# A change to a kernel

A Trainium2 kernel in raw Bass. Each change is traced through the code before it is run; then its result is given, and at the end why.

## The inputs

From the reference program:

~~~python
kernel_name = 'mk_seq_postln_d1_jaxref_r8_f0c93c'
~~~

The reference program's inputs, by name, type and shape:

~~~text
L0_attn_x: float32 [8, 512, 256]
L0_attn_Wq: float32 [16, 256, 16]
L0_attn_bq: float32 [16, 16]
L0_attn_Wk: float32 [16, 256, 16]
L0_attn_bk: float32 [16, 16]
L0_attn_Wv: float32 [16, 256, 16]
L0_attn_bv: float32 [16, 16]
L0_attn_Wo: float32 [256, 256]
L0_attn_bo: float32 [256]
L0_ffn_gate_w: float32 [256, 768]
L0_ffn_up_w: float32 [256, 768]
L0_ffn_down_w: float32 [768, 256]
L0_ffn_gate_scale: float32 [768]
L0_ffn_up_scale: float32 [768]
L0_ffn_down_scale: float32 [256]
~~~

## The kernel

This version passes the check below. Parts that the changes do not touch are left out, as marked.

~~~python
import concourse.bass as bass
from concourse import mybir
from concourse.alu_op_type import AluOpType as ALU
from contextlib import ExitStack
F32 = mybir.dt.float32
F32R = mybir.dt.float32r
BF16 = mybir.dt.bfloat16
FP8 = mybir.dt.float8e4
ACT = mybir.ActivationFunctionType
AX = mybir.AxisListType
def layer(nc, x, xT_in, wq, bq, wk, bk, wv, bv, wo, bo, gate_w, up_w, down_w, gate_s, up_s, down_s, out):
    B, T, C = x.shape
    D = 16
    H = C // D
    HG = 4
    G = H // HG
    P = 128
    TB = T // P
    KC = C // P
    I = gate_w.shape[1]
    IC = I // P
    SCALE = float(D) ** -0.5
    EPS = 1e-5
    NP = 6
    RM, RP = 2, 2 + NP * D
    MG = 5
    RA = RP + -(-P // MG)
    R0 = RP // 32 * 32
    HW = 32
    NCONST = 2
    NLATE = 5
    CONSTS = 8 + 2 * MG
    QC = KC * I // 4
    NQ = 3 * KC * I // QC
    QW = 8 * NQ // 3
    W = B * G
    NU = 10
    NM = 6
    q_scratch = nc.dram_tensor("q_scratch", (H * D, NP, T), BF16, kind="Internal").ap()
    k_scratch = nc.dram_tensor("k_scratch", (H * D, NP, T), BF16, kind="Internal").ap()
    m_scratch = nc.dram_tensor("m_scratch", (G, TB, RM, HG, P), BF16, kind="Internal").ap()
    ctx = ExitStack()
    with ctx:
        def sb(name, shape, dt=F32):
            return ctx.enter_context(nc.sbuf_tensor(name, shape, dt))
        def sem(name):
            return ctx.enter_context(nc.semaphore(name))
        ident = sb("ident", [P, P])
        ident_bf = sb("ident_bf", [P, P], BF16)
        half = sb("half", [P, TB])
# ... lines 51 to 53 left out
        s_gate, s_up = sb("s_gate", [P, IC]), sb("s_up", [P, IC])
        w_gate, w_up = sb("w_gate", [P, KC, I], F32R), sb("w_up", [P, KC, I], F32R)
        w_down = sb("w_down", [P, IC, C], F32R)
# ... lines 57 to 66 left out
        moments2 = sb("moments2", [P, TB, 2])
        veps2, rstd2 = sb("veps2", [P, TB]), sb("rstd2", [P, TB])
# ... lines 69 to 75 left out
        def carve(cols, dt=F32):
            return place[0].enter_context(nc.sbuf_tensor(next(names), [P, cols], dt))[:, :]
# ... lines 78 to 95 left out
        hT_h, hT_l = (carve(2 * KC * T, F32R).rearrange("p (z k t) -> p z k t", z=2, k=KC) for _ in range(2))
        sgate = carve(3 * T).rearrange("p (z t) -> p z t", z=3)
        f_full = carve(3 * T).rearrange("p (z t) -> p z t", z=3)
        f_h, f_l = (carve(2 * IC * T, F32R).rearrange("p (z k t) -> p z k t", z=2, k=IC) for _ in range(2))
        ps = ctx.enter_context(nc.psum_tensor("ps", [P, 8, T], F32))
        MX, TM, YB, MB = 2, 5, 6, 7
        max_bf = ps[:, TM, :].bitcast(BF16)
        row_halves = [ps[0:RM, bank, :].bitcast(BF16) for bank in (0, YB)]
        GATE, UP, DOWN = (2, 3, 0), (4, 5, 1), 6
        LAST = (6, 7, 2, 4)
        resid_v = resid[:, :].rearrange("p (n b c) -> p n b c", n=B, b=TB)
        means_v = means[:, :].rearrange("p (n b) -> p n b", n=B)
        rstd_v = rstd[:, :].rearrange("p (n b) -> p n b", n=B)
        q_in, k_in, bias_in = sem("q_in"), sem("k_in"), sem("bias_in")
        const_in, late_in = sem("const_in"), sem("late_in")
        warm_ready, act_warmed, zeros_loaded = sem("warm_ready"), sem("act_warmed"), sem("zeros_loaded")
        pool_const = sem("pool_const")
        mask_filled, mask_filled_late = sem("mask_filled"), sem("mask_filled_late")
        dve_const = sem("dve_const")
# ... lines 115 to 132 left out
        yT_out = sem("yT_out")
# ... lines 134 to 136 left out
        o_full, o_out = sem("o_full"), sem("o_out")
# ... lines 138 to 141 left out
        hhi_ready, hlo_ready = sem("hhi_ready"), sem("hlo_ready")
        gu_full, sg_ready, f_ready = sem("gu_full"), sem("sg_ready"), sem("f_ready")
        fhi_ready, flo_ready = sem("fhi_ready"), sem("flo_ready")
        down_full, down_out = sem("down_full"), sem("down_out")
        ysum_ready, veps2_ready, rstd2_ready = sem("ysum_ready"), sem("veps2_ready"), sem("rstd2_ready")
        st2_ready, mom2_ready, y_ready = sem("st2_ready"), sem("mom2_ready"), sem("y_ready")
        stored = sem("stored")
        def wait(eng, s, value):
            if value > 0:
                eng.wait_ge(s, value)
        ONES = 1.0019378662109375
        def fill_mask(eng, stack, rows, g):
            return eng.tensor_copy(stack[R0:RA, g:g + 2].rearrange("p g h (b t) -> p (g h b) t", b=TB),
                                   rows[R0:RA, :].unsqueeze(1).to_broadcast([RA - R0, 2 * HG * TB, P]))
        block = ctx.enter_context(nc.Block())
        MAXIMA = ((3, (0, 1)), (2, (0, 1)), (3, (2, 3)), (2, (2, 3)), (1, (0, 1, 2, 3)), (0, (0, 1, 2, 3)))
        def max_cols(u, h):
            i, heads = MAXIMA[u]
            at = (h - heads[0]) * (T if i > 1 else P * (i + 1))
            return MX + 2 * (u % 2) + at // T, at % T
        def prob_cols(j, h):
            return ((h, 0), (HG + h, 0), (2 * HG + h // 2, 2 * P * (h % 2)), (HG + h, 3 * P))[j]
        def groups_done(n, t):
            return NU * (G * n + 2 * t + 2)
        def attention_over(eng):
            for s, count in [(st_full, NU * W), (max_full, NM * W), (pv_done, 2 * W), (mT_full, W),
                             (late_in, 16 * NLATE)]:
                eng.wait_ge(s, count)
            for k in range(4):
                eng.wait_ge(part_stored[k], 48 * B)
                eng.wait_ge(lo_ready[k], B)
                eng.wait_ge(mrow_stored[k], 16 * (B if k else B - 1))
        @block.sync
        def _(sp):
# ... lines 176 to 190 left out
            def load_stack(n, g):
                t = g // 2
                if n:
                    sp.wait_ge(st_full, NU * (G * (n - 1) + g + 1))
                sp.wait_ge(part_stored[2 * t], (n + 1) * 48)
                sp.wait_ge(part_stored[2 * t + 1], (n + 1) * 48)
                rows = slice(64 * g, 64 * g + 64)
                sp.dma_start(q_st[RM:RP, g], q_scratch[rows].rearrange("(h d) a t -> (d a) h t", d=D)).then_inc(stack_loaded[g], 16)
                sp.dma_start(k_st[RM:RP, g], k_scratch[rows].rearrange("(h d) a t -> (d a) h t", d=D)).then_inc(stack_loaded[g], 16)
                if n:
                    sp.dma_start(q_st[0:RM, g], zero_rows[:, :].unsqueeze(1).to_broadcast([RM, HG, T])).then_inc(stack_loaded[g], 16)
            def store_mrow(n, g):
                sp.wait_ge(mT_out, n * G + g + 1)
                sp.dma_start(m_scratch[g].rearrange("i a h p -> (i a h) p"), mrow[0:TB * RM * HG, :]).then_inc(mrow_stored[g], 16)
            def load_mrow(n, g):
                sp.wait_ge(mrow_stored[g], (n + 1 if g else n) * 16)
                sp.dma_start(q_st[0:RM, g].rearrange("a h (i p) -> a h i p", i=TB),
                             m_scratch[g].rearrange("i a h p -> a h i p")).then_inc(mrow_loaded[g], 16)
            def load_xT(n):
                wait(sp, v_full, 2 * (n - 1))
                wait(sp, qk_full, 4 * (n - 1))
                sp.dma_start(xT[:, n % 2], xT_in[n]).then_inc(xT_loaded[n % 2], 16)
            def load_x(n):
                sp.dma_start(resid_v[:, n], x[n].rearrange("(b p) c -> p b c", p=P)).then_inc(x_loaded[n % 2], 16)
            def load_raw(m):
                w, q = ((gate_w, KC), (up_w, KC), (down_w, IC))[m]
                sp.dma_start(w_raw[m][:].rearrange("p (k n) -> p k n", k=q),
                             w.rearrange("(k p) n -> p k n", p=P)).then_inc(w_loaded[m], 16)
# ... lines 219 to 281 left out
        def _(pool):
            pool.memset(mask_q[:], 0.0).then_inc(pool_const, 1)
            pool.memset(mask_k[:], 0.0).then_inc(pool_const, 1)
            pool.memset(ident_bf[:], 0.0).then_inc(pool_const, 1)
            pool.memset(ident[:], 0.0).then_inc(pool_const, 1)
            pool.memset(half[:], -0.5).then_inc(pool_const, 1)
            done = [5]
            def refill(tile, fill, compare, base, pattern, channel):
                pool.wait_ge(pool_const, done[0])
                pool.affine_select(out=tile, in_=tile, compare_op=compare, fill=fill, base=base,
                                   pattern=pattern, channel_multiplier=channel).then_inc(pool_const, 1)
                done[0] += 1
# ... lines 294 to 300 left out
            assert done[0] == CONSTS
            pool.memset(k_st[0:RM, 2:G].rearrange("p g h t -> p (g h t)").bitcast(F32), ONES).then_inc(mask_filled_late, 1)
            def add_bias(n):
                pool.wait_ge(x_loaded[n % 2], (n // 2 + 1) * 16)
                if n == 0:
                    pool.wait_ge(late_in, 16 * NLATE)
                r = resid_v[:, n]
                pool.tensor_tensor(r, r, b_o[:].unsqueeze(1).to_broadcast([P, TB, C]), ALU.add).then_inc(xb_ready, 1)
            def lo_part(n, k):
                pool.wait_ge(mid_ready[k], n + 1)
                pool.tensor_tensor(part[:, k, 2, :], rest[:, k % 2, :], part[:, k, 1, :], ALU.subtract).then_inc(lo_ready[k], 1)
            def mask_units(w, first, last, blocks, pattern):
                pool.wait_ge(exp_done, NU * w + last + 1)
                pool.affine_select(out=blocks, in_=blocks, compare_op=ALU.is_ge, fill=0.0, base=0,
                                   pattern=[*pattern, [1, P]], channel_multiplier=-1).then_inc(masked, 1)
            def take_rstd(n):
                pool.wait_ge(veps_ready, n + 1)
                pool.tensor_tensor(rstd_v[:, n], veps[:], half[:], ALU.pow).then_inc(rstd_ready, 1)
            for n in range(B):
                for g in range(G):
# ... lines 321 to 325 left out
                        add_bias(n)
                    mask_units(w, 4, 7, probs[:, HG:2 * HG, 0:P], [[0, HG]])
                    mask_units(w, 4, 7, probs[:, HG:2 * HG, 3 * P:T], [[0, HG]])
                    mask_units(w, 8, 9, probs[:, 2 * HG:NU, :].rearrange("p u (v t) -> p (u v) t", v=2)[:, :, 0:P], [[0, HG]])
                    if split:
                        lo_part(n + 1, g + 1)
                    if g == 3 and n:
                        take_rstd(n - 1)
            attention_over(pool)
            def f_lo(n, par, ic):
                pool.wait_ge(fhi_ready, n * IC + ic + 1)
                pool.tensor_tensor(f_l[:, par, ic, :], f_full[:, ic % 3, :], f_h[:, par, ic, :].bitcast(F32),
                                   ALU.subtract).then_inc(flo_ready, 1)
            def take_rstd2(n):
                pool.wait_ge(veps2_ready, n + 1)
                pool.tensor_tensor(rstd2[:], veps2[:], half[:], ALU.pow).then_inc(rstd2_ready, 1)
            for ic in range(IC):
                f_lo(0, 0, ic)
                if ic == 4:
                    take_rstd(B - 1)
            for n in range(B):
                if n + 1 < B:
                    for ic in range(IC - 1):
                        f_lo(n + 1, 1 - n % 2, ic)
                take_rstd2(n)
                if n + 1 < B:
                    f_lo(n + 1, 1 - n % 2, IC - 1)
        @block.scalar
        def _(act):
            def hi_part(n, k, bank=MB):
                bias = (b_q if k % 2 == 0 else b_k)[:, k // 2:k // 2 + 1]
                wait(act, part_stored[k], n * 48)
                act.wait_ge(qk_full, n * 4 + k + 1)
                act.activation(part[:, k, 0, :], ps[:, bank, :], ACT.Identity, bias=bias).then_inc(hi_ready, 1)
            def mid_part(n, k, src=None):
                act.wait_ge(rest_ready, n * 4 + k + 1)
                act.activation(part[:, k, 1, :], rest[:, k % 2, :] if src is None else src, ACT.Copy).then_inc(mid_ready[k], 1)
            def empty_mT(w):
                act.wait_ge(mT_full, w + 1)
                v = w - 1
                wait(act, mrow_stored[v % G], (v // G + 1 if v % G else v // G) * 16)
                act.activation(mrow[0:TB * RM * HG, :], max_bf[0:TB * RM * HG, 0:P], ACT.Copy).then_inc(mT_out, 1)
            def empty_ynT(n, c, bank=TM):
                act.wait_ge(ynT_full, n * 2 + c + 1)
                wait(act, o_full, n * 2)
                act.activation(ynT[:, c, :], ps[:, bank, :], ACT.Copy).then_inc(ynT_out, 1)
            def exps(w, u):
                act.wait_ge(st_full, NU * w + u + 1)
                if u == 0:
                    wait(act, pv_done, 2 * (w - 1) + 1)
                if u == HG:
                    wait(act, pv_done, 2 * (w - 1) + 2)
                act.activation(probs[:, u, :], ps[:, u % 2, :], ACT.Exp, scale=SCALE).then_inc(exp_done, 1)
            def empty_y(w):
                act.wait_ge(pv_done, 2 * w + 2)
                wait(act, yt_full, w)
                act.activation(yT, ps[:, YB, :], ACT.Copy).then_inc(yT_out, 1)
            def h_hi(n, par, c, bank):
                act.wait_ge(t_full, n * 2 + c + 1)
                wait(act, gu_full, (n - 1) * IC)
                act.activation(hT_h[:, par, c, :], ps[:, bank, :], ACT.Copy).then_inc(hhi_ready, 1)
            act.dma_start(w_q[:], wq.rearrange("(k p) n -> p k n", p=P)).then_inc(q_in, 16)
            act.dma_start(w_k[:], wk.rearrange("(k p) n -> p k n", p=P)).then_inc(k_in, 16)
# ... lines 389 to 403 left out
            act.wait_ge(rows_full, 1)
            act.activation(q_st[0:RM, 0, 0:2, :].rearrange("a h t -> a (h t)"), row_halves[0], ACT.Copy).then_inc(mT_out, 1)
            for n in range(B):
                for g in range(G):
# ... lines 408 to 435 left out
                    exps(w, 9)
                    if g == 0 and n:
                        empty_ynT(n - 1, 1)
                    if g == 3:
                        empty_ynT(n, 0, MB if last_n else TM)
                    if split:
                        mid_part(n + 1, g + 1)
            empty_y(W - 1)
            attention_over(act)
            def silu(n, ic):
                act.wait_ge(gu_full, n * IC + ic + 1)
                wait(act, f_ready, n * IC + ic - 2)
                act.activation(sgate[:, ic % 3, :], ps[:, GATE[ic % 3], :], ACT.Silu, scale=s_gate[:, ic:ic + 1]).then_inc(sg_ready, 1)
            def f_hi(n, par, ic):
                act.wait_ge(f_ready, n * IC + ic + 1)
                wait(act, down_full, (n - 1) * 2)
                act.activation(f_h[:, par, ic, :], f_full[:, ic % 3, :], ACT.Copy).then_inc(fhi_ready, 1)
            for n in range(B):
                for ic in range(IC):
                    if n == 0 and ic == 2:
                        empty_ynT(B - 1, 1, MB)
                    if n > 0 and n + 1 < B and ic == 4:
                        for c in range(KC):
                            h_hi(n + 1, 1 - n % 2, c, DOWN + c)
                    silu(n, ic)
                    if ic:
                        f_hi(n, n % 2, ic - 1)
                f_hi(n, n % 2, IC - 1)
        @block.vector
        def _(dve):
            dve.memset(zero_rows[:], 0.0).then_inc(dve_const, 1)
            dve.memset(warm[:], 0.0).then_inc(warm_ready, 1)
            dve.memset(k_st[0:RM, 0:2].rearrange("p g h t -> p (g h t)").bitcast(F32), ONES).then_inc(dve_const, 1)
            dve.wait_ge(pool_const, 5 + MG)
            for g in (0, 2):
                fill_mask(dve, q_st, mask_q, g).then_inc(mask_filled, 1)
            def first_rest(k):
                dve.wait_ge(hi_ready, k + 1)
                dve.scalar_tensor_tensor(probs[:, k, :], ps[:, MX + k, :], (b_q, b_k)[k % 2][:, k // 2:k // 2 + 1],
                                         part[:, k, 0, :], ALU.add, ALU.subtract).then_inc(rest_ready, 1)
            def first_lo(k):
                dve.wait_ge(mid_ready[k], 1)
                dve.tensor_tensor(part[:, k, 2, :], probs[:, k, :], part[:, k, 1, :], ALU.subtract).then_inc(lo_ready[k], 1)
            def rest_part(n, k):
                if n > 1 or k > 1:
                    dve.wait_ge(lo_ready[(k + 2) % 4], n if k < 2 else n + 1)
                dve.wait_ge(hi_ready, n * 4 + k + 1)
                dve.scalar_tensor_tensor(rest[:, k % 2, :], ps[:, MB, :], (b_q, b_k)[k % 2][:, k // 2:k // 2 + 1],
                                         part[:, k, 0, :], ALU.add, ALU.subtract).then_inc(rest_ready, 1)
            def quantize(q):
                m, op = q // QW, q % QW
# ... lines 487 to 509 left out
            def first_step(w):
                return 3 * (w - 2) + 3 * max(w + 2 - W, 0)
            def take_max(w, u):
# ... lines 513 to 521 left out
                else:
                    src = ps[:, bank, :].rearrange("p (h t) -> p h t", h=HG)
                dve.tensor_reduce(nmax[:, i, heads[0]:heads[-1] + 1], src, AX.X, ALU.max, negate=True).then_inc(max_taken, 1)
            def split_max(w):
                dve.wait_ge(max_taken, NM * w + NM)
                wait(dve, mT_full, w)
                dve.tensor_copy(mpart[:, :, 0, :], nmax).then_inc(mhi_ready, 1)
                dve.wait_ge(mhi_ready, w + 1)
                dve.tensor_tensor(mpart[:, :, 1, :], nmax, mpart[:, :, 0, :], ALU.subtract).then_inc(mpart_ready, 1)
            def normalize_y(w):
                n, g = w // G, w % G
                y = ps[:, YB, :].rearrange("p (b h w) -> p b h w", b=TB, h=HG)
                dve.wait_ge(yt_full, w + 1)
                wait(dve, yn_ready, w)
                dve.reciprocal(rsum, y[:, :, :, D]).then_inc(sum_ready, 1)
                dve.wait_ge(sum_ready, w + 1)
                wait(dve, ynT_full, n * 2)
                dve.tensor_tensor(yn[:, :, HG * D * g:HG * D * (g + 1)].rearrange("p b (h d) -> p b h d", h=HG),
                                  y[:, :, :, 0:D], rsum.unsqueeze(3).to_broadcast([P, TB, HG, D]), ALU.mult).then_inc(yn_ready, 1)
            def empty_v(n, v, bank=MB):
                dve.wait_ge(v_full, n * 2 + v + 1)
                wait(dve, pv_done, 2 * G * (n - 1))
                dve.tensor_tensor(v_st[:, n % 2, 2 * v:2 * v + 2, :, 0:D],
                                  ps[:, bank, :].rearrange("p (b h d) -> p b h d", b=2, h=H),
                                  b_v[:].rearrange("p (h d) -> p h d", d=D).unsqueeze(1).to_broadcast([P, 2, H, D]),
                                  ALU.add).then_inc(v_out, 1)
            def empty_o(n, v):
                dve.wait_ge(o_full, n * 2 + v + 1)
                dve.wait_ge(xb_ready, n + 1)
                r = resid_v[:, n, 2 * v:2 * v + 2, :]
                dve.tensor_tensor(r, ps[:, MB, :].rearrange("p (b c) -> p b c", b=2), r, ALU.add).then_inc(o_out, 1)
            def take_stats(n, tb):
                dve.wait_ge(o_out, n * 2 + 2)
                if tb == 0:
                    wait(dve, mom_copied, n)
                dve.bn_stats(stats[:, tb, :], resid_v[:, n, tb, :]).then_inc(st1_ready, 1)
            def take_moments(n):
                dve.wait_ge(st1_ready, (n + 1) * TB)
                for tb in range(TB):
                    dve.bn_aggr(moments[:, tb, :], stats[:, tb, :]).then_inc(mom_ready, 1)
                wait(dve, rstd_ready, n)
                dve.wait_ge(mom_ready, (n + 1) * TB)
                dve.tensor_scalar(veps[:], moments[:, :, 1], EPS, None, ALU.add).then_inc(veps_ready, 1)
                dve.tensor_copy(means_v[:, n], moments[:, :, 0]).then_inc(mom_copied, 1)
            def norm_in(n):
                dve.wait_ge(rstd_ready, n + 1)
                dve.wait_ge(mom_copied, n + 1)
                for tb in range(TB):
                    r = resid_v[:, n, tb, :]
                    dve.tensor_scalar(r, r, means_v[:, n, tb:tb + 1], rstd_v[:, n, tb:tb + 1],
                                      ALU.subtract, ALU.mult).then_inc(h_ready, 1)
            def h_lo(n, par, c, bank):
                dve.wait_ge(hhi_ready, n * 2 + c + 1)
                dve.tensor_tensor(hT_l[:, par, c, :], ps[:, bank, :], hT_h[:, par, c, :].bitcast(F32), ALU.subtract).then_inc(hlo_ready, 1)
            for k in (0, 2):
                first_rest(k)
# ... lines 578 to 596 left out
            for n in range(B):
                for g in range(G):
# ... lines 599 to 640 left out
                    if more:
                        take_max(w + 2, 4)
                        take_max(w + 2, 5)
                        split_max(w + 2)
                    else:
                        for q in range(3):
                            quantize(first_step(w) + 3 + q)
                    if last_n and g == 1:
                        norm_in(0)
                        norm_in(1)
            normalize_y(W - 1)
            attention_over(dve)
            def fuse(n, ic):
                dve.wait_ge(sg_ready, n * IC + ic + 1)
                wait(dve, flo_ready, n * IC + ic - 2)
                dve.scalar_tensor_tensor(f_full[:, ic % 3, :], ps[:, UP[ic % 3], :], s_up[:, ic:ic + 1],
                                         sgate[:, ic % 3, :], ALU.mult, ALU.mult).then_inc(f_ready, 1)
            def sum_out(n, v):
                dve.wait_ge(down_full, n * 2 + v + 1)
                if v == 0:
                    wait(dve, y_ready, n * TB)
                y = y_sum[:, 2 * v:2 * v + 2]
                if n + 1 < B:
                    down_v = ps[:, DOWN + v, :].rearrange("p (b c) -> p b c", b=2)
                else:
                    down_v = ps[:, LAST[2 * v]:LAST[2 * v + 1] + 1:LAST[2 * v + 1] - LAST[2 * v], 0:C]
                dve.tensor_tensor(y, down_v,
                                  s_down[:].unsqueeze(1).to_broadcast([P, 2, C]), ALU.mult).then_inc(down_out, 1)
                dve.wait_ge(down_out, n * 2 + v + 1)
                dve.tensor_tensor(y, y, resid_v[:, n, 2 * v:2 * v + 2], ALU.add).then_inc(ysum_ready, 1)
            def out_stats(n, v):
                wait(dve, mom2_ready, n * TB)
                dve.wait_ge(ysum_ready, n * 2 + v + 1)
                for tb in (2 * v, 2 * v + 1):
                    dve.bn_stats(stats[:, tb, :], y_sum[:, tb, :]).then_inc(st2_ready, 1)
            def out_moments(n):
                dve.wait_ge(st2_ready, (n + 1) * TB)
                for tb in range(TB):
                    dve.bn_aggr(moments2[:, tb, :], stats[:, tb, :]).then_inc(mom2_ready, 1)
                dve.wait_ge(mom2_ready, (n + 1) * TB)
                dve.tensor_scalar(veps2[:], moments2[:, :, 1], EPS, None, ALU.add).then_inc(veps2_ready, 1)
            def norm_out(n):
                dve.wait_ge(rstd2_ready, n + 1)
                wait(dve, stored, n * 16)
                for tb in range(TB):
                    dve.tensor_scalar(y_out[:, tb, :], y_sum[:, tb, :], moments2[:, tb, 0:1], rstd2[:, tb:tb + 1],
                                      ALU.subtract, ALU.mult).then_inc(y_ready, 1)
            for ic in range(IC):
                fuse(0, ic)
                if ic in (2, 3):
                    empty_o(B - 1, ic - 2)
                if ic == 4:
                    for tb in range(TB):
                        take_stats(B - 1, tb)
                    take_moments(B - 1)
            for n in range(B):
                par, nxt, nxt2 = n % 2, n + 1 < B, n + 2 < B
                if nxt:
                    fuse(n + 1, 0)
                if n:
                    norm_out(n - 1)
                if nxt:
                    fuse(n + 1, 1)
                if nxt2:
                    norm_in(n + 2)
                if nxt:
                    fuse(n + 1, 2)
                sum_out(n, 0)
                if not nxt:
                    out_stats(n, 0)
                sum_out(n, 1)
                if nxt:
                    fuse(n + 1, 3)
                if nxt2:
                    for c in range(KC):
                        h_lo(n + 2, par, c, DOWN + c)
                if nxt:
                    out_stats(n, 0)
                    out_stats(n, 1)
                    fuse(n + 1, 4)
                    out_moments(n)
                    fuse(n + 1, 5)
                else:
                    out_stats(n, 1)
                    out_moments(n)
                    norm_out(n)
        @block.tensor
        def _(pe):
            OUT = {"qk": (rest_ready, 4), "v": (v_out, 2), "ynT": (ynT_out, 2), "o": (o_out, 2), "hT": (hlo_ready, 2)}
            last = [None]
            def take_bank(n, kind, idx):
                if last[0] is not None:
                    ln, lkind, lidx = last[0]
                    s_out, per = OUT[lkind]
                    pe.wait_ge(s_out, ln * per + lidx + 1)
                last[0] = (n, kind, idx)
            def halves(half):
                return range(2) if half is None else (half,)
            def project_qk(n, k, half=None, bank=MB):
                if not half:
                    if bank == MB:
                        take_bank(n, "qk", k)
                    pe.wait_ge(xT_loaded[n % 2], (n // 2 + 1) * 16)
                wt, t = (w_q, w_k)[k % 2], k // 2
                for c in halves(half):
                    m = pe.matmul(ps[:, bank, :], wt[:, c, P * t:P * t + P], xT[:, n % 2, c, :], start=c == 0, stop=c == KC - 1)
                if half != 0:
                    m.then_inc(qk_full, 1)
            def project(half, v, xs, weights, full_sem, bank=MB):
                for q in halves(half):
                    tb = 2 * v + q
                    for c in range(KC):
                        m = pe.matmul(ps[:, bank, C * q:C * q + C], xs[:, c, P * tb:P * tb + P], weights[:, c, :],
                                      start=c == 0, stop=c == KC - 1)
                if half != 0:
                    m.then_inc(full_sem, 1)
            def project_v(n, v, half=None, bank=MB):
                if not half and bank == MB:
                    take_bank(n, "v", v)
                project(half, v, xT[:, n % 2], w_v, v_full, bank)
            def transpose_max(w):
                pe.wait_ge(mpart_ready, w + 1)
                if w >= G and w % G in (1, 2):
                    pe.wait_ge(ynT_out, 2 * (w // G - 1) + w % G)
                pe.transpose(max_bf[0:TB * RM * HG, 0:P], mpart.rearrange("p i a h -> p (i a h)"), ident_bf[:]).then_inc(mT_full, 1)
            def first_rows():
                pe.wait_ge(mpart_ready, 1)
                for v in range(2):
                    for h in range(2):
                        for i in range(TB):
                            m = pe.transpose(row_halves[v][:, T * h + P * i:T * h + P * i + P], mpart[:, i, :, 2 * v + h], ident_bf[:])
                    m.then_inc(mT_full if v else rows_full, 1)
            def transpose_y(w):
                pe.wait_ge(yT_out, w + 1)
                for tb in range(TB):
                    m = pe.transpose(ps[:, YB, P * tb:P * tb + P], yT[:, P * tb:P * tb + P], ident[:])
                m.then_inc(yt_full, 1)
            def transpose_yn(n, c, w=None):
                if w is None:
                    take_bank(n, "ynT", c)
                else:
                    pe.wait_ge(max_taken, NM * min(w + 2, W - 1) + 4)
                pe.wait_ge(yn_ready, n * 4 + 2 * c + 2)
                for tb in range(TB):
                    m = pe.transpose(ps[:, MB if w is None else TM, P * tb:P * tb + P], yn[:, tb, P * c:P * c + P], ident[:])
                m.then_inc(ynT_full, 1)
            def project_o(n, v, half=None):
                if not half:
                    take_bank(n, "o", v)
                    if n == 0:
                        pe.wait_ge(late_in, 16 * NLATE)
                    pe.wait_ge(ynT_out, n * 2 + 1)
                for q in range(2):
                    tb = 2 * v + q
                    for c in range(KC):
                        if half is None or half == (0 if (q, c) == (0, 0) else 1):
                            if c == 1:
                                pe.wait_ge(ynT_out, (n + 1) * 2)
                            m = pe.matmul(ps[:, MB, C * q:C * q + C], ynT[:, c, P * tb:P * tb + P], w_o[:, c, :],
                                          start=c == 0, stop=c == KC - 1)
                if half != 0:
                    m.then_inc(o_full, 1)
# ... lines 803 to 819 left out
            def scores(w, u):
# ... lines 821 to 824 left out
                elif u == 0:
                    pe.wait_ge(mrow_loaded[g], (w // G + 1 if g else w // G) * 16)
                wait(pe, exp_done, NU * w + u - 1)
                if u < HG:
# ... lines 829 to 837 left out
            def attend(w, j):
                g = w % G
                for h in range(HG):
                    u, c0 = prob_cols(j, h)
                    m = pe.matmul(ps[HW * h:HW * h + HW, YB, P * j:T], v_st[:, (w // G) % 2, j, HG * g + h, :],
                                  probs[:, u, c0:c0 + T - P * j], start=j == 0, stop=j == TB - 1)
                return m
            def attend_first(w):
                pe.wait_ge(masked, 4 * w + 1)
                wait(pe, yn_ready, w)
                pe.wait_ge(v_out, 2 * (w // G) + 2)
                attend(w, 0).then_inc(pv_done, 1)
            def attend_rest(w):
                pe.wait_ge(masked, 4 * w + 4)
                attend(w, 1)
                attend(w, 2)
                attend(w, 3).then_inc(pv_done, 1)
            def transpose_h(n, c, bank):
                for tb in range(TB):
                    m = pe.transpose(ps[:, bank, P * tb:P * tb + P], resid_v[:, n, tb, P * c:P * c + P], ident[:])
                m.then_inc(t_full, 1)
            def first_hT(n, c):
                take_bank(n, "hT", c)
                pe.wait_ge(h_ready, (n + 1) * TB)
                transpose_h(n, c, MB)
            def keep_warm(count):
                for _ in range(count):
                    pe.matmul(ps[:, 1, :], warm[:, 0:P], warm[:], start=True, stop=True)
# ... lines 866 to 882 left out
            for u in range(NM):
                scores_max(0, u)
                if u:
                    keep_warm(2)
            def work(n, g, i, half):
                if n + 1 < B and g in (0, 2):
                    project_qk(n + 1, g + i, half)
                elif n and g == 1:
                    project_o(n - 1, i, half)
                elif n + 1 < B and g == 3:
                    project_v(n + 1, i, half)
                elif n + 1 == B and g > 1 and half == 0:
                    first_hT(g - 2, i)
# ... lines 896 to 907 left out
            for n in range(B):
                for g in range(G):
# ... lines 910 to 945 left out
                    if g == 3:
                        transpose_yn(n, 0, w if n + 1 < B else None)
                    if more:
                        scores_max(w + 2, 5)
            attend_rest(W - 1)
            pe.wait_ge(quant, 8 * NQ)
            pe.wait_ge(exp_done, NU * W)
            pe.wait_ge(max_taken, NM * W)
            def make_hT(n):
                pe.wait_ge(h_ready, (n + 1) * TB)
                wait(pe, down_out, (n - 1) * 2)
                for c in range(KC):
                    transpose_h(n, c, DOWN + c)
            def gate_up(n, par, ic):
                if ic == 0:
                    pe.wait_ge(hlo_ready, (n + 1) * 2)
                wait(pe, f_ready, n * IC + ic - 2)
                for wt, bank in ((w_gate, GATE[ic % 3]), (w_up, UP[ic % 3])):
                    for c in range(KC):
                        for hT in (hT_h, hT_l):
                            m = pe.matmul(ps[:, bank, :], wt[:, c, P * ic:P * ic + P], hT[:, par, c, :],
                                          start=c == 0 and hT is hT_h, stop=c == KC - 1 and hT is hT_l)
                m.then_inc(gu_full, 1)
            def down(n, par, nxt):
                wait(pe, down_out, n * 2)
                pe.wait_ge(hlo_ready, (n + 2) * 2 if nxt else B * 2)
                def one(tb, ic, o):
                    for f in (f_h, f_l):
                        m = pe.matmul(o, f[:, par, ic, P * tb:P * tb + P], w_down[:, ic, :],
                                      start=ic == 0 and f is f_h, stop=ic == IC - 1 and f is f_l)
                    return m
                if nxt:
                    for tb in range(TB):
                        for ic in range(IC):
                            if tb == 0:
                                pe.wait_ge(flo_ready, n * IC + ic + 1)
                            m = one(tb, ic, ps[:, DOWN + tb // 2, C * (tb % 2):C * (tb % 2) + C])
                        if tb % 2:
                            m.then_inc(down_full, 1)
                else:
                    for ic in range(IC):
                        pe.wait_ge(flo_ready, n * IC + ic + 1)
                        for tb in range(TB):
                            if tb < 2 or ic > 3:
                                m = one(tb, ic, ps[:, LAST[tb], 0:C])
                            elif ic == 3:
                                for i in range(ic + 1):
                                    one(tb, i, ps[:, LAST[tb], 0:C])
                            if tb % 2 and ic == IC - 1:
                                m.then_inc(down_full, 1)
            gate_up(0, 0, 0)
            transpose_y(W - 1)
            gate_up(0, 0, 1)
            transpose_yn(B - 1, 1)
            gate_up(0, 0, 2)
            project_o(B - 1, 0)
            gate_up(0, 0, 3)
            project_o(B - 1, 1)
            gate_up(0, 0, 4)
            gate_up(0, 0, 5)
            pe.wait_ge(yT_out, W)
            pe.wait_ge(o_out, B * 2)
            for n in range(B):
                par, nxt, nxt2 = n % 2, n + 1 < B, n + 2 < B
                if nxt:
                    for ic in range(3):
                        gate_up(n + 1, 1 - par, ic)
                down(n, par, nxt)
                if nxt:
                    gate_up(n + 1, 1 - par, 3)
                if nxt2:
                    make_hT(n + 2)
                if nxt:
                    gate_up(n + 1, 1 - par, 4)
                    gate_up(n + 1, 1 - par, 5)
def kernel(**inputs):
    import numpy as np
    import concourse.bacc as bacc
    from concourse import mybir as mb
    from concourse.bass_utils import run_bass_kernel_spmd as run
    a = {n[3:]: np.ascontiguousarray(v) for n, v in inputs.items()}
    for n in ("attn_Wq", "attn_Wk", "attn_Wv"):
        a[n] = np.ascontiguousarray(a[n].transpose(1, 0, 2)).reshape(a[n].shape[1], -1)
    for n in ("attn_bq", "attn_bk", "attn_bv"):
        a[n] = a[n].reshape(-1)
    for n in ("attn_bq", "attn_bk", "ffn_gate_scale", "ffn_up_scale"):
        a[n] = np.ascontiguousarray(a[n].reshape(-1, 128).T)
    b, t, c = a["attn_x"].shape
    a["attn_xT"] = np.ascontiguousarray(a["attn_x"].reshape(b, t, c // 128, 128).transpose(0, 3, 2, 1))
    nc = bacc.Bacc("TRN2", target_bir_lowering=False, num_devices=1)
    names = ["attn_x", "attn_xT", "attn_Wq", "attn_bq", "attn_Wk", "attn_bk", "attn_Wv", "attn_bv", "attn_Wo", "attn_bo",
             "ffn_gate_w", "ffn_up_w", "ffn_down_w", "ffn_gate_scale", "ffn_up_scale", "ffn_down_scale"]
    args = [nc.dram_tensor("in_" + n, a[n].shape, mb.dt.from_np(a[n].dtype), kind="ExternalInput").ap() for n in names]
    out = nc.dram_tensor("out", a["attn_x"].shape, mb.dt.float32, kind="ExternalOutput").ap()
    layer(nc, *args, out)
    r = run(nc, [{"in_" + n: a[n] for n in names}], core_ids=[0])
    return r.results[0]["out"]
~~~

## The check

Each version is built for the chip and then run in the instruction-level simulator with its race detector on. The run must end, and the outputs must be finite and agree with the reference within bounds. A version can fail by a data race, a semaphore race, a deadlock, NaN or inf, wrong values, a read of memory that it has not written, or a refusal by the build. The simulator fills memory that was never written with NaN and refuses most reads of bytes that still belong to an earlier tile.

## Change 1, to the kernel above

~~~diff
--- before.py
+++ after.py
@@ -102,7 +102,7 @@
         max_bf = ps[:, TM, :].bitcast(BF16)
         row_halves = [ps[0:RM, bank, :].bitcast(BF16) for bank in (0, YB)]
         GATE, UP, DOWN = (2, 3, 0), (4, 5, 1), 6
-        LAST = (6, 7, 2, 4)
+        LAST = (2, 7)
         resid_v = resid[:, :].rearrange("p (n b c) -> p n b c", n=B, b=TB)
         means_v = means[:, :].rearrange("p (n b) -> p n b", n=B)
         rstd_v = rstd[:, :].rearrange("p (n b) -> p n b", n=B)
@@ -153,6 +153,9 @@
         def fill_mask(eng, stack, rows, g):
             return eng.tensor_copy(stack[R0:RA, g:g + 2].rearrange("p g h (b t) -> p (g h b) t", b=TB),
                                    rows[R0:RA, :].unsqueeze(1).to_broadcast([RA - R0, 2 * HG * TB, P]))
+        WIDTH = [T] * (B - 1) + [T // 2]
+        def chunk(n, j):
+            return j % IC, slice(T // 2 * (j // IC), T // 2 * (j // IC) + T // 2) if n == B - 1 else slice(0, T)
         block = ctx.enter_context(nc.Block())
         MAXIMA = ((3, (0, 1)), (2, (0, 1)), (3, (2, 3)), (2, (2, 3)), (1, (0, 1, 2, 3)), (0, (0, 1, 2, 3)))
         def max_cols(u, h):
@@ -332,24 +335,27 @@
                     if g == 3 and n:
                         take_rstd(n - 1)
             attention_over(pool)
-            def f_lo(n, par, ic):
-                pool.wait_ge(fhi_ready, n * IC + ic + 1)
-                pool.tensor_tensor(f_l[:, par, ic, :], f_full[:, ic % 3, :], f_h[:, par, ic, :].bitcast(F32),
+            def f_lo(n, j):
+                ic, cols = chunk(n, j)
+                pool.wait_ge(fhi_ready, n * IC + j + 1)
+                pool.tensor_tensor(f_l[:, n % 2, ic, cols], f_full[:, j % 3, 0:WIDTH[n]], f_h[:, n % 2, ic, cols].bitcast(F32),
                                    ALU.subtract).then_inc(flo_ready, 1)
-            def take_rstd2(n):
-                pool.wait_ge(veps2_ready, n + 1)
-                pool.tensor_tensor(rstd2[:], veps2[:], half[:], ALU.pow).then_inc(rstd2_ready, 1)
+            def take_rstd2(n, tbs=slice(0, TB)):
+                pool.wait_ge(veps2_ready, n + 1 + (1 if tbs.start else 0))
+                pool.tensor_tensor(rstd2[:, tbs], veps2[:, tbs], half[:, tbs], ALU.pow).then_inc(rstd2_ready, 1)
             for ic in range(IC):
-                f_lo(0, 0, ic)
+                f_lo(0, ic)
                 if ic == 4:
                     take_rstd(B - 1)
-            for n in range(B):
-                if n + 1 < B:
-                    for ic in range(IC - 1):
-                        f_lo(n + 1, 1 - n % 2, ic)
+            for n in range(B - 1):
+                for ic in range(IC - 1):
+                    f_lo(n + 1, ic)
                 take_rstd2(n)
-                if n + 1 < B:
-                    f_lo(n + 1, 1 - n % 2, IC - 1)
+                f_lo(n + 1, IC - 1)
+            for j in range(IC, 2 * IC):
+                f_lo(B - 1, j)
+            for v in range(2):
+                take_rstd2(B - 1, slice(2 * v, 2 * v + 2))
         @block.scalar
         def _(act):
             def hi_part(n, k, bank=MB):
@@ -442,16 +448,19 @@
                         mid_part(n + 1, g + 1)
             empty_y(W - 1)
             attention_over(act)
-            def silu(n, ic):
-                act.wait_ge(gu_full, n * IC + ic + 1)
-                wait(act, f_ready, n * IC + ic - 2)
-                act.activation(sgate[:, ic % 3, :], ps[:, GATE[ic % 3], :], ACT.Silu, scale=s_gate[:, ic:ic + 1]).then_inc(sg_ready, 1)
-            def f_hi(n, par, ic):
-                act.wait_ge(f_ready, n * IC + ic + 1)
+            def silu(n, j):
+                ic, _ = chunk(n, j)
+                act.wait_ge(gu_full, n * IC + j + 1)
+                wait(act, f_ready, n * IC + j - 2)
+                act.activation(sgate[:, j % 3, 0:WIDTH[n]], ps[:, GATE[j % 3], 0:WIDTH[n]], ACT.Silu,
+                               scale=s_gate[:, ic:ic + 1]).then_inc(sg_ready, 1)
+            def f_hi(n, j):
+                ic, cols = chunk(n, j)
+                act.wait_ge(f_ready, n * IC + j + 1)
                 wait(act, down_full, (n - 1) * 2)
-                act.activation(f_h[:, par, ic, :], f_full[:, ic % 3, :], ACT.Copy).then_inc(fhi_ready, 1)
+                act.activation(f_h[:, n % 2, ic, cols], f_full[:, j % 3, 0:WIDTH[n]], ACT.Copy).then_inc(fhi_ready, 1)
             for n in range(B):
-                for ic in range(IC):
+                for ic in range(IC if n + 1 < B else 2 * IC):
                     if n == 0 and ic == 2:
                         empty_ynT(B - 1, 1, MB)
                     if n > 0 and n + 1 < B and ic == 4:
@@ -459,8 +468,8 @@
                             h_hi(n + 1, 1 - n % 2, c, DOWN + c)
                     silu(n, ic)
                     if ic:
-                        f_hi(n, n % 2, ic - 1)
-                f_hi(n, n % 2, IC - 1)
+                        f_hi(n, ic - 1)
+                f_hi(n, ic)
         @block.vector
         def _(dve):
             dve.memset(zero_rows[:], 0.0).then_inc(dve_const, 1)
@@ -650,20 +659,21 @@
                         norm_in(1)
             normalize_y(W - 1)
             attention_over(dve)
-            def fuse(n, ic):
-                dve.wait_ge(sg_ready, n * IC + ic + 1)
-                wait(dve, flo_ready, n * IC + ic - 2)
-                dve.scalar_tensor_tensor(f_full[:, ic % 3, :], ps[:, UP[ic % 3], :], s_up[:, ic:ic + 1],
-                                         sgate[:, ic % 3, :], ALU.mult, ALU.mult).then_inc(f_ready, 1)
+            def fuse(n, j):
+                ic, _ = chunk(n, j)
+                dve.wait_ge(sg_ready, n * IC + j + 1)
+                wait(dve, flo_ready, n * IC + j - 2)
+                dve.scalar_tensor_tensor(f_full[:, j % 3, 0:WIDTH[n]], ps[:, UP[j % 3], 0:WIDTH[n]], s_up[:, ic:ic + 1],
+                                         sgate[:, j % 3, 0:WIDTH[n]], ALU.mult, ALU.mult).then_inc(f_ready, 1)
             def sum_out(n, v):
                 dve.wait_ge(down_full, n * 2 + v + 1)
                 if v == 0:
                     wait(dve, y_ready, n * TB)
                 y = y_sum[:, 2 * v:2 * v + 2]
-                if n + 1 < B:
+                if n + 1 < B or v == 0:
                     down_v = ps[:, DOWN + v, :].rearrange("p (b c) -> p b c", b=2)
                 else:
-                    down_v = ps[:, LAST[2 * v]:LAST[2 * v + 1] + 1:LAST[2 * v + 1] - LAST[2 * v], 0:C]
+                    down_v = ps[:, LAST[0]:LAST[1] + 1:LAST[1] - LAST[0], 0:C]
                 dve.tensor_tensor(y, down_v,
                                   s_down[:].unsqueeze(1).to_broadcast([P, 2, C]), ALU.mult).then_inc(down_out, 1)
                 dve.wait_ge(down_out, n * 2 + v + 1)
@@ -673,16 +683,17 @@
                 dve.wait_ge(ysum_ready, n * 2 + v + 1)
                 for tb in (2 * v, 2 * v + 1):
                     dve.bn_stats(stats[:, tb, :], y_sum[:, tb, :]).then_inc(st2_ready, 1)
-            def out_moments(n):
-                dve.wait_ge(st2_ready, (n + 1) * TB)
-                for tb in range(TB):
+            def out_moments(n, tbs=range(TB)):
+                dve.wait_ge(st2_ready, n * TB + tbs[-1] + 1)
+                for tb in tbs:
                     dve.bn_aggr(moments2[:, tb, :], stats[:, tb, :]).then_inc(mom2_ready, 1)
-                dve.wait_ge(mom2_ready, (n + 1) * TB)
-                dve.tensor_scalar(veps2[:], moments2[:, :, 1], EPS, None, ALU.add).then_inc(veps2_ready, 1)
-            def norm_out(n):
-                dve.wait_ge(rstd2_ready, n + 1)
+                dve.wait_ge(mom2_ready, n * TB + tbs[-1] + 1)
+                part_b = slice(tbs[0], tbs[-1] + 1)
+                dve.tensor_scalar(veps2[:, part_b], moments2[:, part_b, 1], EPS, None, ALU.add).then_inc(veps2_ready, 1)
+            def norm_out(n, tbs=range(TB)):
+                dve.wait_ge(rstd2_ready, n + 1 + (1 if tbs[0] else 0))
                 wait(dve, stored, n * 16)
-                for tb in range(TB):
+                for tb in tbs:
                     dve.tensor_scalar(y_out[:, tb, :], y_sum[:, tb, :], moments2[:, tb, 0:1], rstd2[:, tb:tb + 1],
                                       ALU.subtract, ALU.mult).then_inc(y_ready, 1)
             for ic in range(IC):
@@ -693,37 +704,40 @@
                     for tb in range(TB):
                         take_stats(B - 1, tb)
                     take_moments(B - 1)
-            for n in range(B):
-                par, nxt, nxt2 = n % 2, n + 1 < B, n + 2 < B
-                if nxt:
-                    fuse(n + 1, 0)
+            for n in range(B - 1):
+                par, nxt2 = n % 2, n + 2 < B
+                fuse(n + 1, 0)
                 if n:
                     norm_out(n - 1)
-                if nxt:
-                    fuse(n + 1, 1)
+                fuse(n + 1, 1)
                 if nxt2:
                     norm_in(n + 2)
-                if nxt:
-                    fuse(n + 1, 2)
+                fuse(n + 1, 2)
                 sum_out(n, 0)
-                if not nxt:
-                    out_stats(n, 0)
                 sum_out(n, 1)
-                if nxt:
-                    fuse(n + 1, 3)
+                fuse(n + 1, 3)
                 if nxt2:
                     for c in range(KC):
                         h_lo(n + 2, par, c, DOWN + c)
-                if nxt:
-                    out_stats(n, 0)
-                    out_stats(n, 1)
-                    fuse(n + 1, 4)
-                    out_moments(n)
-                    fuse(n + 1, 5)
-                else:
-                    out_stats(n, 1)
-                    out_moments(n)
-                    norm_out(n)
+                out_stats(n, 0)
+                out_stats(n, 1)
+                fuse(n + 1, 4)
+                out_moments(n)
+                fuse(n + 1, 5)
+            for j in range(IC, IC + 3):
+                fuse(B - 1, j)
+            norm_out(B - 2)
+            sum_out(B - 1, 0)
+            fuse(B - 1, IC + 3)
+            fuse(B - 1, IC + 4)
+            out_stats(B - 1, 0)
+            fuse(B - 1, IC + 5)
+            out_moments(B - 1, range(0, 2))
+            sum_out(B - 1, 1)
+            out_stats(B - 1, 1)
+            out_moments(B - 1, range(2, TB))
+            norm_out(B - 1, range(0, 2))
+            norm_out(B - 1, range(2, TB))
         @block.tensor
         def _(pe):
             OUT = {"qk": (rest_ready, 4), "v": (v_out, 2), "ynT": (ynT_out, 2), "o": (o_out, 2), "hT": (hlo_ready, 2)}
@@ -956,14 +970,15 @@
                 wait(pe, down_out, (n - 1) * 2)
                 for c in range(KC):
                     transpose_h(n, c, DOWN + c)
-            def gate_up(n, par, ic):
-                if ic == 0:
+            def gate_up(n, j):
+                ic, cols = chunk(n, j)
+                if j == 0:
                     pe.wait_ge(hlo_ready, (n + 1) * 2)
-                wait(pe, f_ready, n * IC + ic - 2)
-                for wt, bank in ((w_gate, GATE[ic % 3]), (w_up, UP[ic % 3])):
+                wait(pe, f_ready, n * IC + j - 2)
+                for wt, bank in ((w_gate, GATE[j % 3]), (w_up, UP[j % 3])):
                     for c in range(KC):
                         for hT in (hT_h, hT_l):
-                            m = pe.matmul(ps[:, bank, :], wt[:, c, P * ic:P * ic + P], hT[:, par, c, :],
+                            m = pe.matmul(ps[:, bank, 0:WIDTH[n]], wt[:, c, P * ic:P * ic + P], hT[:, n % 2, c, cols],
                                           start=c == 0 and hT is hT_h, stop=c == KC - 1 and hT is hT_l)
                 m.then_inc(gu_full, 1)
             def down(n, par, nxt):
@@ -974,50 +989,40 @@
                         m = pe.matmul(o, f[:, par, ic, P * tb:P * tb + P], w_down[:, ic, :],
                                       start=ic == 0 and f is f_h, stop=ic == IC - 1 and f is f_l)
                     return m
-                if nxt:
-                    for tb in range(TB):
-                        for ic in range(IC):
-                            if tb == 0:
-                                pe.wait_ge(flo_ready, n * IC + ic + 1)
-                            m = one(tb, ic, ps[:, DOWN + tb // 2, C * (tb % 2):C * (tb % 2) + C])
-                        if tb % 2:
-                            m.then_inc(down_full, 1)
-                else:
+                for tb in range(TB if nxt else 2):
                     for ic in range(IC):
-                        pe.wait_ge(flo_ready, n * IC + ic + 1)
-                        for tb in range(TB):
-                            if tb < 2 or ic > 3:
-                                m = one(tb, ic, ps[:, LAST[tb], 0:C])
-                            elif ic == 3:
-                                for i in range(ic + 1):
-                                    one(tb, i, ps[:, LAST[tb], 0:C])
-                            if tb % 2 and ic == IC - 1:
-                                m.then_inc(down_full, 1)
-            gate_up(0, 0, 0)
-            transpose_y(W - 1)
-            gate_up(0, 0, 1)
-            transpose_yn(B - 1, 1)
-            gate_up(0, 0, 2)
-            project_o(B - 1, 0)
-            gate_up(0, 0, 3)
-            project_o(B - 1, 1)
-            gate_up(0, 0, 4)
-            gate_up(0, 0, 5)
-            pe.wait_ge(yT_out, W)
-            pe.wait_ge(o_out, B * 2)
-            for n in range(B):
-                par, nxt, nxt2 = n % 2, n + 1 < B, n + 2 < B
-                if nxt:
-                    for ic in range(3):
-                        gate_up(n + 1, 1 - par, ic)
-                down(n, par, nxt)
-                if nxt:
-                    gate_up(n + 1, 1 - par, 3)
+                        if tb == 0:
+                            pe.wait_ge(flo_ready, n * IC + ic + 1)
+                        m = one(tb, ic, ps[:, DOWN + tb // 2, C * (tb % 2):C * (tb % 2) + C])
+                    if tb % 2:
+                        m.then_inc(down_full, 1)
+            def last_down():
+                n = B - 1
+                pe.wait_ge(f_ready, n * IC + IC + 4)
+                pe.wait_ge(down_out, n * 2)
+                for ic in range(IC):
+                    pe.wait_ge(flo_ready, n * IC + IC + ic + 1)
+                    for tb in (2, 3):
+                        for f in (f_h, f_l):
+                            m = pe.matmul(ps[:, LAST[tb - 2], 0:C], f[:, n % 2, ic, P * tb:P * tb + P], w_down[:, ic, :],
+                                          start=ic == 0 and f is f_h, stop=ic == IC - 1 and f is f_l)
+                m.then_inc(down_full, 1)
+            for n in range(B - 1):
+                par, nxt2 = n % 2, n + 2 < B
+                for ic in range(3):
+                    gate_up(n + 1, ic)
+                down(n, par, True)
+                gate_up(n + 1, 3)
                 if nxt2:
                     make_hT(n + 2)
-                if nxt:
-                    gate_up(n + 1, 1 - par, 4)
-                    gate_up(n + 1, 1 - par, 5)
+                gate_up(n + 1, 4)
+                gate_up(n + 1, 5)
+            for j in range(IC, IC + 3):
+                gate_up(B - 1, j)
+            down(B - 1, (B - 1) % 2, False)
+            for j in range(IC + 3, 2 * IC):
+                gate_up(B - 1, j)
+            last_down()
 def kernel(**inputs):
     import numpy as np
     import concourse.bacc as bacc
~~~

### Trace

**Step 1. The diff, in order.**
- `LAST` goes from `(6, 7, 2, 4)` to `(2, 7)`, which are PSUM bank numbers.
- `WIDTH` and `chunk(n, j)` are new. The last batch element runs 2*IC half-width chunks and the others run IC full ones.
- Pool: `f_lo(n, j)` writes `f_l` columns. `take_rstd2` takes a column slice. The loops now run `range(B - 1)` plus a tail.
- Scalar: `silu` and `f_hi` are indexed by `j`, with 2*IC trips for the last n.
- Vector: `fuse`, `sum_out`, `out_moments` and `norm_out` are altered, and the final loop is split into `range(B - 1)` plus a tail.
- Tensor: `gate_up(n, j)` is altered, `down` is shortened and `last_down` is new. The driver sequence is rewritten, and the old lines from `gate_up(0, 0, 0)` to `pe.wait_ge(o_out, B * 2)` are deleted.
- Lines left out include parts of quantize, scores, scores_max, store_parts and take_max. None is needed below.

**Step 2. Constants.** The vector body calls `fuse(n + 1, 0)` to `fuse(n + 1, 5)`, so IC = 6. `LAST[0]:LAST[1] + 1:LAST[1] - LAST[0]` is 2:8:5, so banks 2 and 7. With T = 512 (one bank), `WIDTH` is 512, and 256 for n = B-1. `chunk(B-1, 6)` gives ic 0 and columns 256 to 512; `chunk(B-1, 11)` gives ic 5 and the same columns. All of these lie inside their tensors.

**Step 3. Bank 2 in `last_down`: can it overwrite a gate result still being read?** `GATE[j % 3]` is bank 2 for j = 0, 3, 6, 9. The last reader is `silu(B-1, 9)`. `last_down` waits `f_ready >= n*6 + 10`, the increment of `fuse(B-1, 9)`, which itself waited for `sg_ready` of silu 9. Chunks 10 and 11 use banks 3/5 and 0/... with `GATE[1]`=3, `UP[1]`=5, `GATE[2]`=0, `UP[2]`=1 or 6 according to `UP`.

**Step 4. Correction of the bank list.** `GATE, UP, DOWN = (2, 3, 0), (4, 5, 1), 6`, so chunk 11 uses banks 0 and 1, and chunk 10 uses 3 and 5. Neither touches 2 or 7. Bank 7 was last read by `sum_out(B-2, 1)`, and `pe.wait_ge(down_out, n * 2)` closes that. In bank 6, `down(B-1)` runs tb 0 to its end and then tb 1. The Trainium skill says that a first matmul clears bits and not data, so the finished tb 0 result stays.

**Step 5. Tail counters.** `out_moments(B-1, range(0, 2))` waits `st2_ready >= (B-1)*4 + 2`, supplied by `out_stats(B-1, 0)`. Its `veps2_ready` increment is number B, and pool's first `take_rstd2(B-1, slice(0, 2))` waits B + 1 + 0 - 1 = B. The second waits B + 1, which is the second increment. `norm_out(B-1, ...)` waits `rstd2_ready` at B and then B + 1. These agree. `norm_out(B-2)` precedes `sum_out(B-1, 0)`, which waits `y_ready >= (B-1)*4`, so `y_sum` is free by then.

**Step 6. Who issues the n = 0 gate and up products?** Scalar still runs `for n in range(B)`, and `silu(0, 0)` does `act.wait_ge(gu_full, 1)`. Vector still runs `for ic in range(IC): fuse(0, ic)`, and pool still runs `f_lo(0, ic)` for six chunks. On tensor, every call now reads `gate_up(n + 1, ...)` for n from 0 up to B-2, or `gate_up(B - 1, j)`. The smallest n passed is 1, so no call produces chunk set 0. The six deleted `gate_up(0, 0, ic)` lines have no replacement.

**Step 7. What else went with the deleted block?** These calls went: `transpose_y(W - 1)`, `transpose_yn(B - 1, 1)`, `project_o(B - 1, 0)` and `project_o(B - 1, 1)`, with the waits on `yT_out` and `o_out`. Their consumers remain: `normalize_y(W - 1)` and `empty_o(B - 1, ic - 2)` on vector, and `empty_ynT(B - 1, 1, MB)` on scalar.

**Step 8. Could a left-out line issue `transpose_y(W - 1)` earlier?** It waits `yT_out >= W`. The W-th increment is `empty_y(W - 1)`, placed after scalar's attention loop, and it waits `pv_done >= 2 * W`. That count comes from the printed `attend_rest(W - 1)`, which follows tensor's attention loop. Every tensor line from there to the end is printed, and none calls `transpose_y`. An earlier call would block tensor before `attend_rest(W - 1)` and hang as well. So `yt_full` cannot reach W.

**Step 9. Vector.** `normalize_y(W - 1)` runs `dve.wait_ge(yt_full, w + 1)`, which is W. It can be met by nothing, so vector stops there and never reaches `attention_over(dve)` or any `fuse`.

**Step 10. Tensor.** After `attend_rest(W - 1)` and the quant, exp and max waits, the first call is `gate_up(1, 0)`. With `hlo_ready >= 4` granted, the next line is `wait(pe, f_ready, n * IC + j - 2)` = 6 + 0 - 2 = 4. `f_ready` has one source, `fuse`, on the blocked vector engine. Tensor stops before issuing a single new matmul. If B were 1, the loop would be empty and the n = 0 calls would begin at j = 6; the old schedule with `norm_in(1)` and `first_hT` on n = 0 and 1 shows that B is at least 2.

**Step 11. Scalar and pool.** Scalar finishes `empty_y(W - 1)` and `attention_over`, then blocks in `silu(0, 0)` on `gu_full >= 1`, which stays 0. Pool blocks in `f_lo(0, 0)` on `fhi_ready >= 1`, which needs `f_hi(0, 0)` on scalar, after `silu(0, 1)`. Even with vector released, the ring f_ready, sg_ready, gu_full, f_ready would stay shut, so there are two independent hangs.

**Step 12. Could a different failure be met first?** The new accesses all sit in `gate_up`, `silu`, `f_hi`, `fuse`, `f_lo`, the down products and the output tail. From Steps 9 to 11 none of them executes, so no new race, NaN or wrong value is reached. For the build: the sliced operands stay float32 or F32R, start at element-aligned columns, keep 128 partitions, and `pow` on pool reads SBUF only. The strided PSUM read has one PSUM tensor input. Nothing there invites a refusal on legality.

**Step 13. Weighing.** The half-width split itself traces cleanly in banks and counts. The certain fault is the removed tensor block: vector waits for ever on `yt_full` at W, and tensor waits on `f_ready` at 4, on every schedule. The forecast is a hang at the change from attention to the feed-forward part.

Verdict before the run: it deadlocks (chance of passing: 2 in 100).

### Result

The version deadlocked.

~~~text
DeadlockException: Deadlock detected!
simulate(): machine quiescent with 55 timeline(s) still parked — deadlock:
  core 0 I-1057: parked on SemWait { wait: SyncWait { sync_type: semaphore, id: 182, ant_name: Some("fhi_ready"), wait_mode: sem_ge_imm, wait_value: Some(1), wait_reg: None }, receive_overhead_ns: 35 }
  core 0 I-2318: parked on SemWait { wait: SyncWait { sync_type: semaphore, id: 179, ant_name: Some("gu_full"), wait_mode: sem_ge_imm, wait_value: Some(1), wait_reg: None }, receive_overhead_ns: 8 }
[cut]
~~~

## Trying a fix

Steps 6, 7 and 11 found it: `gu_full` wanting 1 is scalar's `silu(0, 0)`, and `fhi_ready` wanting 1 is pool's `f_lo(0, 0)`. The deleted tensor block must return, interleaved as before, with `gate_up` called through its new two-argument form.

~~~diff
--- before.py
+++ after.py
@@ -1008,4 +1008,16 @@
                                           start=ic == 0 and f is f_h, stop=ic == IC - 1 and f is f_l)
                 m.then_inc(down_full, 1)
+            gate_up(0, 0)
+            transpose_y(W - 1)
+            gate_up(0, 1)
+            transpose_yn(B - 1, 1)
+            gate_up(0, 2)
+            project_o(B - 1, 0)
+            gate_up(0, 3)
+            project_o(B - 1, 1)
+            gate_up(0, 4)
+            gate_up(0, 5)
+            pe.wait_ge(yT_out, W)
+            pe.wait_ge(o_out, B * 2)
             for n in range(B - 1):
                 par, nxt2 = n % 2, n + 2 < B
~~~

The restored calls supply `gu_full`, `yt_full`, `ynT_full` and `o_full` in their old order, and the closing waits free bank 7. The half-width code now executes for the first time. Its counts close: `gate_up(B - 1, 9)` needs `fuse(B - 1, 6)`, and `last_down` needs `fuse(B - 1, 9)`. The remaining risk is the unprinted output stores or a race in the new tail; both look small. Chance of passing: 90 in 100.

The patched version passed the check.

The run confirms that the restored block closes the deadlock and that the half-width code then runs to the end with accepted outputs; the patched version was not run on a chip. The patch cures the fault: it supplies missing products and adds no order beyond the old schedule. The change's split last element stays whole. The ten calls and two waits were tested only together, so the need for each wait is not proven. Of the two closing waits, only the one on `o_out` frees bank 7, after `empty_o(B - 1, 1)` has read it; the one on `yT_out` repeats the count that `transpose_y(W - 1)` already waited for.

## Why change 1 failed

The deciding rule is in the code: a `wait_ge` whose count nothing supplies never ends. Before the change, the tensor block between attention and the `n` loop supplied those counts, since the loop itself starts at `gate_up` of n = 1. A chip would hang too, since the Trainium skill's page "Debugging Trainium Hangs" names unsatisfiable semaphore waits as a cause; not run on a chip.

The trace in hindsight. Step 6 decided it, with steps 7 to 10 adding the second stop on vector and tensor. Step 11 predicted both printed parks; the parks of vector and tensor are not among the printed lines.

Step 3 was false where it gave "`UP[2]`=1 or 6": `UP` is `(4, 5, 1)`, so it is 1, as step 4 set right.

Step 8 covered the left-out lines by argument rather than by guessing at them. The deadlock left the bank and counter checks of steps 3 to 5 unexercised, but the patched version keeps that code and ran through it in the simulator.

To carry over. When a change rewrites a raw Bass engine's schedule and removes a block of calls, list every semaphore those calls raised and check that each count still waited for on the other engines has a remaining producer, first iteration included.
